# Reordered and split input loads: positional rows in two pieces, expert weights loaded per expert from the sync queue between the patch and attention traffic

A Trainium2 kernel in raw Bass, reviewed for correctness before it was run.

## The reference

~~~python
import numpy as np
import jax
import jax.numpy as jnp
def _softmax(x, axis=-1):
    return jax.nn.softmax(x, axis=axis)
def _gelu(x):
    return jax.nn.gelu(x, approximate=True)
def _silu(x):
    return jax.nn.silu(x)
def _sigmoid(x):
    return jax.nn.sigmoid(x)
def _layernorm(x, axis=-1, eps=1e-05):
    m = jnp.mean(x, axis=axis, keepdims=True)
    v = jnp.var(x, axis=axis, keepdims=True)
    return (x - m) / jnp.sqrt(v + eps)
def _scatter_add(tgt, idx, src, axis=0):
    return tgt.at[idx].add(src)
def _segment_sum(src, seg, n):
    return jax.ops.segment_sum(src, seg, n)
kernel_name = 'mk_vit_tower_d1_tok_img768_r4_48a25b'
def setup_inputs(seed: int=0):
    np.random.seed(seed)
    _w = jnp.asarray
    def _rec_inputs():
        import jax
        import jax.numpy as jnp
        _rk = jax.random.key(seed)
        x = -0.000222058 + 0.999998 * jax.random.normal(jax.random.fold_in(_rk, 1), (64, 3, 96, 96), jnp.float32)
        return x
    x = _rec_inputs()
    def _L0_tok_setup():
        import jax, jax.numpy as jnp
        import numpy as np
        from jax import lax
        HIDDEN = 192
        C_IN = 3
        PATCH = 16
        SIDE = 32
        NUM_PATCHES = SIDE * SIDE
        def _position_ids(nb_h, nb_w):
            boundaries = np.arange(1.0 / SIDE, 1.0, 1.0 / SIDE, dtype=np.float32)
            frac_h = np.arange(0.0, 1.0 - 1e-06, 1.0 / nb_h, dtype=np.float32)
            frac_w = np.arange(0.0, 1.0 - 1e-06, 1.0 / nb_w, dtype=np.float32)
            bh = np.searchsorted(boundaries, frac_h, side='right')
            bw = np.searchsorted(boundaries, frac_w, side='right')
            return jnp.asarray((bh[:, None] * SIDE + bw).reshape(-1), dtype=jnp.int32)
        key = jax.random.key(seed)
        k1, k2, k3 = jax.random.split(key, 3)
        pixel_values = jax.random.normal(k1, (32, C_IN, 128, 128), dtype=jnp.float32)
        conv_w = jax.random.normal(k2, (HIDDEN, C_IN, PATCH, PATCH), dtype=jnp.float32) * 0.02
        conv_b = jnp.zeros((HIDDEN,), dtype=jnp.float32)
        pos_table = jax.random.normal(k3, (NUM_PATCHES, HIDDEN), dtype=jnp.float32) * 0.02
        return {'pixel_values': pixel_values, 'conv_w': conv_w, 'conv_b': conv_b, 'pos_table': pos_table}
    _L0_tok_all = _L0_tok_setup()
    _L0_tok_in = {k: v for k, v in _L0_tok_all.items() if k in ('conv_w', 'conv_b', 'pos_table')}
    del _L0_tok_all
    def _L0_attn_setup():
        import jax, jax.numpy as jnp
        import numpy as np
        NHEAD = 12
        EPS = 1e-05
        def layernorm_nobias(x, gamma):
            mu = jnp.mean(x, axis=-1, keepdims=True)
            var = jnp.var(x, axis=-1, keepdims=True)
            return (x - mu) * jax.lax.rsqrt(var + EPS) * gamma
        key = jax.random.key(seed)
        ks = jax.random.split(key, 10)
        b, l, d = (4, 512, 192)
        s = d ** (-0.5)
        return {'x': jax.random.normal(ks[0], (b, l, d), jnp.float32), 'Wq': jax.random.normal(ks[1], (d, d), jnp.float32) * s, 'Wk': jax.random.normal(ks[2], (d, d), jnp.float32) * s, 'bk': jax.random.normal(ks[3], (d,), jnp.float32) * 0.02, 'Wv': jax.random.normal(ks[4], (d, d), jnp.float32) * s, 'bv': jax.random.normal(ks[5], (d,), jnp.float32) * 0.02, 'gq': jnp.ones((d,), jnp.float32), 'gk': jnp.ones((d,), jnp.float32), 'Wo': jax.random.normal(ks[6], (d, d), jnp.float32) * s, 'bo': jnp.zeros((d,), jnp.float32)}
    _L0_attn_all = _L0_attn_setup()
    _L0_attn_in = {k: v for k, v in _L0_attn_all.items() if k in ('Wq', 'Wk', 'bk', 'Wv', 'bv', 'gq', 'gk', 'Wo', 'bo')}
    del _L0_attn_all
    def _L0_ffn_setup():
        import jax, jax.numpy as jnp
        import numpy as np
        D_MODEL = 192
        D_FF = 768
        N_EXPERTS = 9
        key = jax.random.key(seed)
        ks = jax.random.split(key, 7)
        scale = 0.02
        return {'x': jax.random.normal(ks[0], (2, 256, D_MODEL), jnp.float32), 'Ws': jax.random.normal(ks[1], (D_MODEL, N_EXPERTS), jnp.float32) * scale, 'bs': jnp.zeros((N_EXPERTS,), jnp.float32), 'W1': jax.random.normal(ks[2], (N_EXPERTS, D_MODEL, D_FF), jnp.float32) * scale, 'b1': jnp.zeros((N_EXPERTS, D_FF), jnp.float32), 'W2': jax.random.normal(ks[3], (N_EXPERTS, D_FF, D_MODEL), jnp.float32) * scale, 'b2': jnp.zeros((N_EXPERTS, D_MODEL), jnp.float32)}
    _L0_ffn_all = _L0_ffn_setup()
    _L0_ffn_in = {k: v for k, v in _L0_ffn_all.items() if k in ('Ws', 'bs', 'W1', 'b1', 'W2', 'b2')}
    del _L0_ffn_all
    return {'x': x, 'L0_tok_conv_w': _L0_tok_in['conv_w'], 'L0_tok_conv_b': _L0_tok_in['conv_b'], 'L0_tok_pos_table': _L0_tok_in['pos_table'], 'L0_attn_Wq': _L0_attn_in['Wq'], 'L0_attn_Wk': _L0_attn_in['Wk'], 'L0_attn_bk': _L0_attn_in['bk'], 'L0_attn_Wv': _L0_attn_in['Wv'], 'L0_attn_bv': _L0_attn_in['bv'], 'L0_attn_gq': _L0_attn_in['gq'], 'L0_attn_gk': _L0_attn_in['gk'], 'L0_attn_Wo': _L0_attn_in['Wo'], 'L0_attn_bo': _L0_attn_in['bo'], 'L0_ffn_Ws': _L0_ffn_in['Ws'], 'L0_ffn_bs': _L0_ffn_in['bs'], 'L0_ffn_W1': _L0_ffn_in['W1'], 'L0_ffn_b1': _L0_ffn_in['b1'], 'L0_ffn_W2': _L0_ffn_in['W2'], 'L0_ffn_b2': _L0_ffn_in['b2']}
def reference(x, L0_tok_conv_w, L0_tok_conv_b, L0_tok_pos_table, L0_attn_Wq, L0_attn_Wk, L0_attn_bk, L0_attn_Wv, L0_attn_bv, L0_attn_gq, L0_attn_gk, L0_attn_Wo, L0_attn_bo, L0_ffn_Ws, L0_ffn_bs, L0_ffn_W1, L0_ffn_b1, L0_ffn_W2, L0_ffn_b2):
    import jax
    import jax.numpy as jnp
    def _L0_tok_ref(pixel_values, conv_w, conv_b, pos_table):
        import jax, jax.numpy as jnp
        import numpy as np
        from jax import lax
        HIDDEN = 192
        C_IN = 3
        PATCH = 16
        SIDE = 32
        NUM_PATCHES = SIDE * SIDE
        def _position_ids(nb_h, nb_w):
            boundaries = np.arange(1.0 / SIDE, 1.0, 1.0 / SIDE, dtype=np.float32)
            frac_h = np.arange(0.0, 1.0 - 1e-06, 1.0 / nb_h, dtype=np.float32)
            frac_w = np.arange(0.0, 1.0 - 1e-06, 1.0 / nb_w, dtype=np.float32)
            bh = np.searchsorted(boundaries, frac_h, side='right')
            bw = np.searchsorted(boundaries, frac_w, side='right')
            return jnp.asarray((bh[:, None] * SIDE + bw).reshape(-1), dtype=jnp.int32)
        B, _, H, W = pixel_values.shape
        nb_h, nb_w = (H // PATCH, W // PATCH)
        patches = lax.conv_general_dilated(pixel_values, conv_w, window_strides=(PATCH, PATCH), padding='VALID', dimension_numbers=('NCHW', 'OIHW', 'NCHW'))
        patches = patches + conv_b[None, :, None, None]
        embeddings = patches.reshape(B, HIDDEN, nb_h * nb_w).transpose(0, 2, 1)
        pos_ids = _position_ids(nb_h, nb_w)
        pos_emb = pos_table[pos_ids]
        return embeddings + pos_emb[None, :, :]
    def _L0_attn_ref(x, Wq, Wk, bk, Wv, bv, gq, gk, Wo, bo):
        import jax, jax.numpy as jnp
        import numpy as np
        NHEAD = 12
        EPS = 1e-05
        def layernorm_nobias(x, gamma):
            mu = jnp.mean(x, axis=-1, keepdims=True)
            var = jnp.var(x, axis=-1, keepdims=True)
            return (x - mu) * jax.lax.rsqrt(var + EPS) * gamma
        b, l, d = x.shape
        n = NHEAD
        hd = d // n
        scale = hd ** (-0.5)
        q = layernorm_nobias(x @ Wq.T, gq)
        k = layernorm_nobias(x @ Wk.T + bk, gk)
        v = x @ Wv.T + bv
        q = q.reshape(b, l, n, hd).transpose(0, 2, 1, 3)
        k = k.reshape(b, l, n, hd).transpose(0, 2, 1, 3)
        v = v.reshape(b, l, n, hd).transpose(0, 2, 1, 3)
        scores = jnp.einsum('bnqd,bnkd->bnqk', q, k) * scale
        attn = jax.nn.softmax(scores, axis=-2)
        o = jnp.einsum('bnqk,bnkd->bnqd', attn, v)
        o = o.transpose(0, 2, 1, 3).reshape(b, l, d)
        return o @ Wo.T + bo + x
    def _L0_ffn_ref(x, Ws, bs, W1, b1, W2, b2):
        import jax, jax.numpy as jnp
        import numpy as np
        D_MODEL = 192
        D_FF = 768
        N_EXPERTS = 9
        B, S, d = x.shape
        xt = x.reshape(-1, d)
        route_prob = jax.nn.softmax(xt @ Ws + bs, axis=-1)
        p = jnp.max(route_prob, axis=-1)
        routes = jnp.argmax(route_prob, axis=-1)
        h = jax.nn.gelu(jnp.einsum('td,edf->tef', xt, W1) + b1, approximate=False)
        out = jnp.einsum('tef,efd->ted', h, W2) + b2
        common = out[:, 0, :]
        sel = jnp.take_along_axis(out, routes[:, None, None], axis=1)[:, 0, :]
        scaling = (p / jax.lax.stop_gradient(p))[:, None]
        pe = p[:, None]
        final = jnp.where((routes == 0)[:, None], common * scaling, pe * sel + (1.0 - pe) * common)
        return final.reshape(B, S, d)
    h = _L0_tok_ref(x, L0_tok_conv_w, L0_tok_conv_b, L0_tok_pos_table)
    h = h + _L0_attn_ref(_layernorm(h, axis=-1), L0_attn_Wq, L0_attn_Wk, L0_attn_bk, L0_attn_Wv, L0_attn_bv, L0_attn_gq, L0_attn_gk, L0_attn_Wo, L0_attn_bo)
    h = h + _L0_ffn_ref(_layernorm(h, axis=-1), L0_ffn_Ws, L0_ffn_bs, L0_ffn_W1, L0_ffn_b1, L0_ffn_W2, L0_ffn_b2)
    return h
_drawn_inputs = setup_inputs
def setup_inputs(seed=0):
    import zlib
    import numpy as np
    out = dict(_drawn_inputs(seed))
    spreads = {'L0_tok_conv_b': (0.0, 0.1),
     'L0_attn_gq': (1.0, 0.554),
     'L0_attn_gk': (1.0, 0.2),
     'L0_attn_bo': (0.0, 0.1),
     'L0_ffn_bs': (0.0, 0.8),
     'L0_ffn_b1': (0.0, 0.503),
     'L0_ffn_b2': (0.0, 0.1)}
    factors = {'L0_attn_bk': 8.0, 'L0_attn_bv': 3.746, 'L0_ffn_Ws': 4.257}
    for name, (base, spread) in spreads.items():
        noise = np.random.default_rng([zlib.crc32(name.encode()), seed]).standard_normal(out[name].shape)
        drawn = base * np.exp(spread * noise) if base else spread * noise
        out[name] = jnp.asarray(drawn.astype(out[name].dtype))
    for name, factor in factors.items():
        out[name] = (out[name] * factor).astype(out[name].dtype)
    return out
~~~

## The kernel before

This version passed the check below.

Parts that the change does not touch are left out, as marked.

~~~python
from contextlib import ExitStack
import concourse.bass as bass
from concourse import mybir
F32 = mybir.dt.float32
I32 = mybir.dt.int32
ALU = mybir.AluOpType
ACT = mybir.ActivationFunctionType
AX = mybir.AxisListType
P = 128
IMAGES, CHANNELS, SIDE = 64, 3, 96
PATCH = 16
GRID = SIDE // PATCH
SEQ = GRID * GRID
TOKENS = IMAGES * SEQ
TILES = TOKENS // P
D = 192
DB = D - P
PIXELS = CHANNELS * PATCH * PATCH
KC = PIXELS // P
HEADS, HD = 12, 16
HEADS_A = P // HD
PAIRS = HEADS // 2
DFF = 768
FC = DFF // P
FH = DFF // 2
EXPERTS = 9
EPS = 1e-5
GROUPS = (TOKENS + EXPERTS * (P - 1)) // P
STEP_IMAGES = 2
STEPS = IMAGES // STEP_IMAGES
STEP_TOKENS = STEP_IMAGES * SEQ
K2 = 2 * SEQ
TE = TILES * EXPERTS
POS_TABLE_SIDE = 32
CONSTS = {}
_at = 0
for _name, _n in (("ident", P), ("before", P), ("ones", P), ("first", EXPERTS), ("thresholds", TILES),
                  ("groups", GROUPS), ("keep", TE), ("heads_a", HEADS_A), ("heads_b", HEADS - HEADS_A),
                  ("parity", 2)):
    CONSTS[_name] = (_at, _at + _n)
    _at += _n
NCONST = _at
def tile_at(i, k):
    return 2 * i + k, k % 2, i + k // 2
def vit_kernel(nc, patches, conv_w, conv_b, pos, w_qkv, w_o, gq, gk, w_router, w1, w1_rest, w2, b2, consts, out):
    packed = nc.dram_tensor("packed_tokens", (GROUPS * P, D), F32, kind="Internal").ap()
    packed_y = nc.dram_tensor("packed_outputs", (GROUPS * P, D), F32, kind="Internal").ap()
    v_dram = nc.dram_tensor("v_rows", (TOKENS, D), F32, kind="Internal").ap()
    v_by_image = v_dram.rearrange("(n k) d -> k n d", k=SEQ)
    with ExitStack() as ctx:
        def sb(name, cols, dt=F32):
            return ctx.enter_context(nc.sbuf_tensor(name, [P, cols], dt))
        def sem(name):
            return ctx.enter_context(nc.semaphore(name))
        bank = [ctx.enter_context(nc.psum_tensor(f"bank{i}", [P, 512], F32)) for i in range(8)]
        W1A = sb("W1A", EXPERTS * DFF)
        W1B = sb("W1B", EXPERTS * DFF)
        W2 = sb("W2", EXPERTS * FC * D)
        B2 = sb("B2", EXPERTS * D)
        H = sb("H", TILES * D)
        QK = sb("QK", 4 * TOKENS)
        CST = sb("CST", NCONST)
        WO = sb("WO", 2 * D)
        WR = sb("WR", 2 * EXPERTS)
        NEGHALF = sb("NEGHALF", 2)
        LOG = sb("LOG", TE)
        KEEP1 = sb("KEEP1", TILES)
        SHARE = sb("SHARE", TILES)
        SLOT = sb("SLOT", TILES, I32)
        GROUP_EXPERT = sb("GROUP_EXPERT", GROUPS, I32)
        def const(name, rows=P):
            a, b = CONSTS[name]
            return CST[0:rows, a:b]
        ARENA = sb("ARENA", 5800)
        marks = [0]
        def cut(n):
            a = marks[0]
            marks[0] += n
            assert marks[0] <= 5800
            return ARENA[:, a:a + n]
        PT = [cut(KC * P) for _ in range(2)]
        CW = cut(KC * D)
        WQKV = [cut(3 * D) for _ in range(2)]
        XN = [cut(D) for _ in range(2)]
        QKN = [cut(2 * D) for _ in range(2)]
        VST = [cut(D) for _ in range(2)]
        marks[0] = 0
        HS = cut(DFF)
        HT = cut(DFF)
        XR = [cut(D) for _ in range(2)]
        YR = [cut(D) for _ in range(2)]
        OR = [cut(2 * P) for _ in range(2)]
        GR = [cut(D) for _ in range(4)]
        OUTR = [cut(D) for _ in range(4)]
        RT = cut(8 * TE)
        XT = [sb(f"XT{i}", 2 * P) for i in range(2)]
        KR = [sb(f"KR{i}", STEP_IMAGES * HEADS * SEQ) for i in range(2)]
        SB = [sb(f"SB{i}", STEP_IMAGES * PAIRS * SEQ) for i in range(2)]
        PR = [sb(f"PR{i}", STEP_IMAGES * PAIRS * SEQ) for i in range(2)]
        V2 = [sb(f"V2{i}", STEP_IMAGES * D) for i in range(2)]
        VS = [sb(f"VS{i}", STEP_IMAGES * D) for i in range(2)]
        NP2 = STEP_IMAGES * PAIRS
        MX = sb("MX", NP2)
        SM = sb("SM", NP2)
        RC = sb("RC", NP2)
        R2 = sb("R2", 2 * NP2)
        GAIN = sb("GAIN", 4)
        GM = sb("GM", HEADS)
        STH = sb("STH", 6)
        STQK = sb("STQK", 12)
        MVH = [sb(f"MVH{i}", 2) for i in range(2)]
        MVQK = [sb(f"MVQK{i}", 4) for i in range(2)]
        RSH = [sb(f"RSH{i}", 1) for i in range(2)]
        RSQK = [sb(f"RSQK{i}", 2) for i in range(2)]
        VE = sb("VE", 3)
        CB = sb("CB", D)
        SMALL = sb("SMALL", 16 * TILES)
        SMALLE = sb("SMALLE", 8 * EXPERTS)
        GCMP = sb("GCMP", GROUPS * EXPERTS)
        QA, QB = QK[:, 0:TOKENS], QK[:, TOKENS:2 * TOKENS]
        KA, KB = QK[:, 2 * TOKENS:3 * TOKENS], QK[:, 3 * TOKENS:4 * TOKENS]
        XN2 = QK[:, 2 * TOKENS:2 * TOKENS + TILES * D]
        COMMON = QK[:, 0:2 * TOKENS].rearrange("p (g n) -> p g n", g=2)
        consts_in = sem("consts_in")
        pos_in = sem("pos_in")
        patch_w_in = sem("patch_w_in")
        mixer_w_in = sem("mixer_w_in")
        expert_w_in = sem("expert_w_in")
        patch_in = [sem(f"patch_in{i}") for i in range(2)]
        gains_ready = sem("gains_ready")
        set_up = sem("set_up")
        h_set = sem("h_set")
        conv_done = sem("conv_done")
        h_added = sem("h_added")
        h_stats = sem("h_stats")
        h_aggr = sem("h_aggr")
        h_rstd = sem("h_rstd")
# ... lines 138 to 200 left out
        def two_by_two(e, step, lags, tiles):
            last = max(lags)
            first = last + 2 + (tiles - last) % 2
            for s in range(first):
                step(0, [s - lag if s >= lag else None for lag in lags])
            with e.Fori(0, (tiles - first) // 2) as i:
                for u in range(2):
                    step(i, [first + u - lag for lag in lags])
            for s in range(tiles, tiles + last):
                step(0, [s - lag if s - lag < tiles else None for lag in lags])
        @block.sync
        def _(sp):
            sp.dma_start(PT[0], patches[0]).then_inc(patch_in[0], 16)
            sp.dma_start(CW, conv_w).then_inc(patch_w_in, 16)
            sp.dma_start(PT[1], patches[1]).then_inc(patch_in[1], 16)
            sp.dma_start(H[:], pos).then_inc(pos_in, 16)
            sp.dma_start(CB[:], conv_b).then_inc(pos_in, 16)
            sp.dma_start(CST[:], consts).then_inc(consts_in, 16)
            sp.dma_start(WQKV[0], w_qkv[0:P]).then_inc(patch_w_in, 16)
            sp.dma_start(WQKV[1][0:DB + 1], w_qkv[P:D + 1]).then_inc(patch_w_in, 16)
            for row, g in enumerate((gq, gk)):
                sp.dma_start(GAIN[:, row:row + 1], g[0:P]).then_inc(mixer_w_in, 16)
                sp.dma_start(GAIN[0:DB, 2 + row:3 + row], g[P:D]).then_inc(mixer_w_in, 16)
            def patch_step(i, ks):
                if ks[0] is not None:
                    t, par, half = tile_at(i, ks[0])
                    sp.wait_ge(conv_done, t - 1)
                    sp.dma_start(PT[par], patches[bass.ds(t, 1)].rearrange("a p n -> (a p) n")).then_inc(patch_in[par], 16)
                t, par, half = tile_at(i, ks[1])
                sp.wait_ge(v_copied, t + 1)
                sp.dma_start(v_dram[bass.ds(t * P, P)], VST[par]).then_inc(v_stored[par], 16)
            with sp.Fori(0, (TILES - 2) // 2) as i:
                for u in range(2):
                    patch_step(i, [2 + u, u])
            for u in range(2):
                patch_step(0, [None, TILES - 2 + u])
            for dst, src in ((WO[:, 0:D], w_o[0:P]), (WO[0:DB + 1, D:2 * D], w_o[P:D + 1]),
                             (WR[:, 0:EXPERTS], w_router[0:P]), (WR[0:DB + 1, EXPERTS:2 * EXPERTS], w_router[P:D + 1])):
                sp.dma_start(dst, src).then_inc(mixer_w_in, 16)
            for par in range(2):
                sp.wait_ge(v_stored[par], 16 * TILES // 2)
            def v2_load(a, par):
                for copy in range(2):
                    sp.dma_start(V2[par][copy * SEQ:copy * SEQ + SEQ, :].rearrange("p (n d) -> p n d", n=STEP_IMAGES),
                                 v_by_image[:, bass.ds(a * STEP_IMAGES, STEP_IMAGES), :]).then_inc(v2_in[par], 16)
            for a in range(2):
                v2_load(a, a)
            with sp.Fori(0, (STEPS - 2) // 2) as i:
                for u in range(2):
                    a = 2 * i + 2 + u
                    sp.wait_ge(vs_ready, a - 1)
                    v2_load(a, u)
            sp.wait_ge(scattered, 16 * TILES)
            for r in range(2):
                sp.dma_start(XR[r], packed[r * P:r * P + P]).then_inc(xr_in[r], 16)
            with sp.Fori(0, (GROUPS - 2) // 2) as i:
                for u in range(2):
                    sp.wait_ge(ffn_t_done, TILES + 2 * i + u + 1)
                    sp.dma_start(XR[u], packed[bass.ds((2 * i + u + 2) * P, P)]).then_inc(xr_in[u], 16)
                    sp.wait_ge(y_used, TILES + 2 * i + u + 1)
                    sp.dma_start(packed_y[bass.ds((2 * i + u) * P, P)], YR[u]).then_inc(y_stored[u], 16)
            for r in range(GROUPS - 2, GROUPS):
                sp.wait_ge(y_used, TILES + r + 1)
                sp.dma_start(packed_y[r * P:r * P + P], YR[r % 2]).then_inc(y_stored[r % 2], 16)
            for t in range(TILES):
# ... lines 266 to 270 left out
        def _(pe):
            ident = const("ident")
            def conv(i, k):
                t, par, half = tile_at(i, k)
                pe.wait_ge(patch_in[par], 16 * (half + 1))
                if k >= 2:
                    pe.wait_ge(h_added, t - 1)
                for c in range(KC):
                    last = pe.matmul(bank[par][:, 0:D], PT[par][:, c * P:c * P + P], CW[:, c * D:c * D + D],
                                     start=c == 0, stop=c == KC - 1)
                last.then_inc(conv_done, 1)
            def transpose_tile(src, dst):
                pe.transpose(dst[:, 0:P], src[:, 0:P], ident)
                return pe.transpose(dst[0:DB, P:2 * P], src[:, P:D], ident)
            def transpose_xn(i, k):
                t, par, half = tile_at(i, k)
# ... lines 287 to 290 left out
            def project(i, k):
# ... lines 292 to 296 left out
                pe.matmul(bank[3 + par][:, 0:2 * D], x[:, 0:P], WQKV[0][:, 0:2 * D], start=True, stop=False)
                pe.matmul(bank[3 + par][:, 0:2 * D], x[0:DB + 1, P:2 * P], WQKV[1][0:DB + 1, 0:2 * D], start=False, stop=True).then_inc(qk_done, 1)
                if k >= 1:
                    pe.wait_ge(v_copied, t)
                pe.matmul(bank[5][:, 0:D], x[:, 0:P], WQKV[0][:, 2 * D:3 * D], start=True, stop=False)
                pe.matmul(bank[5][:, 0:D], x[0:DB + 1, P:2 * P], WQKV[1][0:DB + 1, 2 * D:3 * D], start=False, stop=True).then_inc(v_done, 1)
            def transpose_qk(i, k):
                t, par, half = tile_at(i, k)
# ... lines 305 to 311 left out
                last.then_inc(qkT_done, 1)
            def patch_step(i, ks):
                for stage, k in zip((conv, transpose_qk, project, transpose_xn), ks):
                    if k is not None:
                        stage(i, k)
            pe.sem_inc(qkT_done, 2)
            pe.wait_ge(consts_in, 16)
            pe.wait_ge(patch_w_in, 48)
            pe.wait_ge(set_up, 2)
            two_by_two(pe, patch_step, (0, 4, 2, 1), TILES)
# ... lines 322 to 359 left out
            def project_o(i, k):
# ... lines 361 to 365 left out
                pe.matmul(bank[0][:, 0:D], o[:, 0:P], WO[:, 0:D], start=True, stop=False)
                pe.matmul(bank[0][:, 0:D], o[0:DB + 1, P:2 * P], WO[0:DB + 1, D:2 * D], start=False, stop=True).then_inc(w_done, 1)
            def ffn_transpose(n, par, guard):
                if guard:
                    pe.wait_ge(ffn_xt, n)
                transpose_tile(XR[par], bank[1]).then_inc(ffn_t_done, 1)
            def ffn_up(n, par, expert, guard):
                pe.wait_ge(ffn_xt, n + 1)
                x = XT[par]
                for g in range(2):
                    if guard:
                        pe.wait_ge(gelu_done, 2 * n - 1 + g)
                    pe.matmul(bank[2 + g][:, 0:FH], x[:, 0:P], W1A[:, bass.ds(expert * DFF + g * FH, FH)], start=True, stop=False)
                    pe.matmul(bank[2 + g][:, 0:FH], x[0:DB + 1, P:2 * P], W1B[0:DB + 1, bass.ds(expert * DFF + g * FH, FH)],
                              start=False, stop=True).then_inc(f1_done, 1)
            def ffn_turn(n, guard):
                if guard:
                    pe.wait_ge(ht_copied, n)
                for g in range(2):
                    pe.wait_ge(gelu_done, 2 * n + 1 + g)
                    for c in range(FC // 2):
                        last = pe.transpose(bank[4 + g][:, c * P:c * P + P], HS[:, g * FH + c * P:g * FH + c * P + P], ident)
                    last.then_inc(ht_done, 1)
            def ffn_down(n, expert, guard):
                pe.wait_ge(ht_copied, n + 1)
                if guard:
                    pe.wait_ge(y_used, n)
                for c in range(FC):
                    last = pe.matmul(bank[6][:, 0:D], HT[:, c * P:c * P + P], W2[:, bass.ds((expert * FC + c) * D, D)],
                                     start=c == 0, stop=c == FC - 1)
                last.then_inc(y_done, 1)
            def route(t, par, guard):
# ... lines 398 to 400 left out
                pe.matmul(bank[7][:, 0:EXPERTS], x[:, 0:P], WR[:, 0:EXPERTS], start=True, stop=False)
                pe.matmul(bank[7][:, 0:EXPERTS], x[0:DB + 1, P:2 * P], WR[0:DB + 1, EXPERTS:2 * EXPERTS],
                          start=False, stop=True).then_inc(router_done, 1)
            def mixer_step(i, ks):
# ... lines 405 to 408 left out
                    t, par, half = tile_at(i, kf)
                    ffn_up(t, par, 0, kf >= 1)
                    route(t, par, kf >= 1)
                if kw is not None:
                    project_o(i, kw)
                if kh is not None:
                    ffn_down(tile_at(i, kh)[0], 0, kh >= 1)
                if kt is not None:
                    t, par, half = tile_at(i, kt)
                    pe.wait_ge(xn2_ready, t + 1)
                    ffn_transpose(t, par, kt >= 1)
            pe.wait_ge(o_copied, STEPS + 2)
            pe.wait_ge(mixer_w_in, 16 * 8)
            pe.wait_ge(expert_w_in, 16 * 4)
            two_by_two(pe, mixer_step, (0, 1, 2, 3), TILES)
            pe.wait_ge(chosen, 1)
            onehot = RT[:, 0:TE]
            pe.wait_ge(h2_added, TILES)
            pe.matmul(bank[0][:, 0:TE], const("before"), onehot, start=True, stop=True)
            pe.matmul(bank[7][:, 0:TE], const("ones"), onehot, start=True, stop=True).then_inc(ranks_done, 1)
            def group_step(i, ks):
                kt, kf, kh = ks
                if kh is not None:
                    n, par, half = tile_at(i, kh)
                    ffn_turn(TILES + n, True)
                if kf is not None:
# ... lines 435 to 437 left out
                if kh is not None:
                    n, par, half = tile_at(i, kh)
                    expert = pe.value_load(GROUP_EXPERT[0:1, bass.ds(n, 1)], min_val=0, max_val=EXPERTS - 1)
                    ffn_down(TILES + n, expert, True)
                if kt is not None:
                    n, par, half = tile_at(i, kt)
                    pe.wait_ge(xr_in[par], 16 * (half + 1))
                    ffn_transpose(TILES + n, par, True)
            pe.wait_ge(groups_ready, 1)
            two_by_two(pe, group_step, (0, 1, 2), GROUPS)
        @block.scalar
        def _(act):
            def load_experts():
                act.dma_start(W1A[:], w1).then_inc(expert_w_in, 16)
                act.dma_start(W1B[0:DB + 1, :], w1_rest).then_inc(expert_w_in, 16)
                act.dma_start(W2[:], w2).then_inc(expert_w_in, 16)
                act.dma_start(B2[:], b2).then_inc(expert_w_in, 16)
            def copy_xt(src, par):
                act.activation(XT[par][:, 0:P], src[:, 0:P], ACT.Copy)
                return act.activation(XT[par][0:DB, P:2 * P], src[0:DB, P:2 * P], ACT.Copy)
            def patch_step(i, ks):
                kx, kv, kq = ks
                if kx is not None:
                    t, par, half = tile_at(i, kx)
                    act.wait_ge(xt_transposed, t + 1)
                    if kx >= 2:
                        act.wait_ge(v_done, t - 1)
                    copy_xt(bank[2], par).then_inc(xt_copied, 1)
                if kv is not None:
# ... lines 467 to 469 left out
                        act.wait_ge(v_stored[par], 16 * half)
                    act.activation(VST[par], bank[5][:, 0:D], ACT.Copy).then_inc(v_copied, 1)
                if kq is not None:
                    t, par, half = tile_at(i, kq)
                    act.wait_ge(qkT_done, t + 3)
                    qk = QK[:, :].rearrange("p (j g n) -> p j g n", j=2, g=2)
                    act.activation(qk[:, :, 0, bass.ds(t * P, P)],
                                   bank[6][:, 0:2 * P].rearrange("p (j n) -> p j n", j=2), ACT.Copy)
                    act.activation(qk[0:DB, :, 1, bass.ds(t * P, P)],
                                   bank[6][0:DB, 2 * P:4 * P].rearrange("p (j n) -> p j n", j=2), ACT.Copy).then_inc(qkT_copied, 1)
            act.sem_inc(qkT_copied, 1)
            act.sem_inc(o_copied, 2)
            act.wait_ge(patch_w_in, 48)
            act.wait_ge(consts_in, 16)
            load_experts()
            two_by_two(act, patch_step, (1, 2, 4), TILES)
            def attention_step(i, ks):
                ke, ko = ks
                if ke is not None:
                    a, par, half = tile_at(i, ke)
                    act.wait_ge(s_shifted, a + 1)
                    if ke >= 2:
                        act.wait_ge(pv_done, a - 1)
                    act.activation(PR[par][0:K2, :], SB[par][0:K2, :], ACT.Exp, scale=HD ** -0.5).then_inc(exp_done, 1)
                if ko is not None:
                    a, par, half = tile_at(i, ko)
                    act.wait_ge(pv_done, a + 1)
                    act.activation(QA[:, bass.ds(a * STEP_TOKENS, STEP_TOKENS)], bank[2 + par][:, 0:STEP_TOKENS], ACT.Copy)
                    act.activation(QB[0:DB, bass.ds(a * STEP_TOKENS, STEP_TOKENS)],
                                   bank[2 + par][0:DB, STEP_TOKENS:2 * STEP_TOKENS], ACT.Copy).then_inc(o_copied, 1)
            two_by_two(act, attention_step, (0, 2), STEPS)
            def gelu(n, guard):
                for g in range(2):
# ... lines 503 to 506 left out
            def mixer_step(i, ks):
                ko, kx, kg = ks
                if ko is not None:
# ... lines 510 to 512 left out
                    act.activation(OR[par][:, 0:P], QA[:, bass.ds(t * P, P)], ACT.Copy)
                    act.activation(OR[par][0:DB, P:2 * P], QB[0:DB, bass.ds(t * P, P)], ACT.Copy).then_inc(or_ready, 1)
                if kg is not None:
                    gelu(tile_at(i, kg)[0], kg >= 1)
                if kx is not None:
# ... lines 518 to 521 left out
                    copy_xt(bank[1], par).then_inc(ffn_xt, 1)
            act.wait_ge(o_copied, STEPS + 2)
            act.wait_ge(set_up, 4)
            two_by_two(act, mixer_step, (0, 1, 2), TILES)
# ... lines 526 to 532 left out
                    n, par, half = tile_at(i, kx)
                    act.wait_ge(ffn_t_done, TILES + n + 1)
                    act.wait_ge(f1_done, 2 * (TILES + n - 1))
                    copy_xt(bank[1], par).then_inc(ffn_xt, 1)
            two_by_two(act, group_step, (0, 1), GROUPS)
        @block.vector
        def _(dve):
            def norm(dst, src, mv, rstd):
                return dve.tensor_scalar(dst, src, mv[:, 0:1], rstd, ALU.subtract, ALU.mult)
            for par in range(2):
                dve.memset(XT[par][DB:DB + 1, P:2 * P], 1.0).then_inc(set_up, 1)
            dve.wait_ge(consts_in, 16)
            dve.wait_ge(mixer_w_in, 64)
            dve.tensor_scalar(GM[:, 0:HEADS_A], const("heads_a"), GAIN[:, 0:1], GAIN[:, 1:2], ALU.mult, ALU.mult)
            dve.tensor_scalar(GM[0:DB, HEADS_A:HEADS], const("heads_b", DB), GAIN[0:DB, 2:3], GAIN[0:DB, 3:4],
                              ALU.mult, ALU.mult).then_inc(gains_ready, 1)
            dve.wait_ge(h_set, 1)
            def patch_step(i, ks):
                kh, kn, ks_, kq = ks
                if kn is not None:
                    t, par, half = tile_at(i, kn)
                    dve.wait_ge(h_rstd, t + 1)
                    if kn >= 2:
                        dve.wait_ge(xt_transposed, t - 1)
                        dve.wait_ge(h_plus_xn, t - 1)
                    norm(XN[par], H[:, bass.ds(t * D, D)], MVH[par], RSH[par][:, 0:1]).then_inc(xn_ready, 1)
                if kq is not None:
                    t, par, half = tile_at(i, kq)
                    dve.wait_ge(qk_rstd, t + 1)
                    dve.wait_ge(qkT_done, t + 1)
                    norm(QKN[par][:, 0:D], bank[3 + par][:, 0:D], MVQK[par][:, 0:2], RSQK[par][:, 0:1])
                    norm(QKN[par][:, D:2 * D], bank[3 + par][:, D:2 * D], MVQK[par][:, 2:4], RSQK[par][:, 1:2]).then_inc(qk_normed, 1)
                if kh is not None:
                    t, par, half = tile_at(i, kh)
                    dve.wait_ge(conv_done, t + 1)
                    h = H[:, bass.ds(t * D, D)]
                    dve.tensor_tensor(h, bank[par][:, 0:D], h, ALU.add).then_inc(h_added, 1)
                if ks_ is not None:
                    t, par, half = tile_at(i, ks_)
                    dve.wait_ge(qk_done, t + 1)
                    for j in range(2):
                        last = dve.bn_stats(STQK[:, 6 * j:6 * j + 6], bank[3 + par][:, j * D:j * D + D])
                    last.then_inc(qk_stats, 1)
                if kh is not None:
                    t, par, half = tile_at(i, kh)
                    dve.wait_ge(h_added, t + 1)
                    ride(dve)
# ... lines 580 to 587 left out
                if kh is not None:
# ... lines 589 to 591 left out
                    dve.bn_aggr(MVH[par][:, :], STH[:, :]).then_inc(h_aggr, 1)
            two_by_two(dve, patch_step, (0, 1, 2, 4), TILES)
            def attention_step(i, ks):
                km, kd = ks
# ... lines 596 to 606 left out
                if km is not None:
                    a, par, half = tile_at(i, km)
                    dve.wait_ge(max_ready, a + 1)
                    dve.tensor_tensor(SB[par][0:K2, :].rearrange("p (m q) -> p m q", q=SEQ),
                                      bank[par][0:K2, 0:NP2 * SEQ].rearrange("p (m q) -> p m q", q=SEQ),
                                      MX[0:K2, :].unsqueeze(2).to_broadcast([K2, NP2, SEQ]), ALU.subtract).then_inc(s_shifted, 1)
                if kd is not None:
                    a, par, half = tile_at(i, kd)
                    dve.wait_ge(denom, 3 * a + 2)
                    dve.tensor_tensor(R2[0:K2, :].rearrange("p (m h) -> p m h", h=2),
                                      RC[0:K2, :].unsqueeze(2).to_broadcast([K2, NP2, 2]),
                                      const("parity", K2).unsqueeze(1).to_broadcast([K2, NP2, 2]), ALU.mult).then_inc(denom, 1)
                    dve.wait_ge(denom, 3 * a + 3)
                    dve.wait_ge(v2_in[par], 32 * (half + 1))
                    dve.tensor_tensor(VS[par][0:K2, :].rearrange("p (m d) -> p m d", d=HD),
                                      V2[par][0:K2, :].rearrange("p (m d) -> p m d", d=HD),
                                      R2[0:K2, :].unsqueeze(2).to_broadcast([K2, 2 * NP2, HD]), ALU.mult).then_inc(vs_ready, 1)
            two_by_two(dve, attention_step, (0, 1), STEPS)
            def take_ht(n, guard):
# ... lines 626 to 631 left out
            def mixer_step(i, ks):
# ... lines 633 to 646 left out
                if kw is not None:
                    t, par, half = tile_at(i, kw)
                    dve.wait_ge(w_done, t + 1)
                    h = H[:, bass.ds(t * D, D)]
                    dve.tensor_tensor(h, bank[0][:, 0:D], h, ALU.add).then_inc(h2_added, 1)
                    dve.wait_ge(h2_added, t + 1)
                    ride(dve)
# ... lines 654 to 657 left out
                if kh is not None:
                    t, par, half = tile_at(i, kh)
                    dve.wait_ge(y_done, t + 1)
                    dve.tensor_tensor(COMMON[:, :, bass.ds(t * (D // 2), D // 2)],
                                      bank[6][:, 0:D].rearrange("p (g n) -> p g n", g=2),
                                      B2[:, 0:D].rearrange("p (g n) -> p g n", g=2), ALU.add).then_inc(y_used, 1)
            dve.wait_ge(h_plus_xn, TILES)
            for par in range(2):
                dve.memset(OR[par][DB:DB + 1, P:2 * P], 1.0).then_inc(set_up, 1)
            two_by_two(dve, mixer_step, (0, 1, 2, 3), TILES)
            steps = [0]
# ... lines 669 to 712 left out
            then(dve.tensor_tensor(by_expert(scratch), by_expert(running)[:, :, TILES - 1].unsqueeze(2).to_broadcast([P, EXPERTS, TILES]),
                                   const("thresholds").unsqueeze(1).to_broadcast([P, EXPERTS, TILES]), ALU.is_gt))
            then(dve.reduce_sum(per_e(0), by_expert(scratch), axis=AX.X))
            then(dve.tensor_tensor_scan(per_e(1), const("ones")[:, 0:EXPERTS], per_e(0), 0.0, ALU.mult, ALU.add))
            then(dve.tensor_tensor(per_e(2), per_e(1), per_e(0), ALU.subtract))
            then(dve.tensor_scalar(per_e(3), per_e(2), float(P), None, ALU.mult))
            then(dve.tensor_tensor(by_expert(before), by_expert(before), per_e(3).unsqueeze(2).to_broadcast([P, EXPERTS, TILES]), ALU.add))
            then(dve.tensor_tensor(by_tile(scratch), bank[0][:, 0:TE].rearrange("p (t e) -> p t e", e=EXPERTS),
                                   before.rearrange("p (e t) -> p t e", t=TILES), ALU.add))
            then(dve.tensor_tensor(scratch, scratch, onehot, ALU.mult))
            then(dve.reduce_sum(top, by_tile(scratch), axis=AX.X))
            dve.tensor_copy(SLOT[:, :], top).then_inc(slots_ready, 1)
            cmp = GCMP[0:1, :].rearrange("p (g e) -> p g e", e=EXPERTS)
            then(dve.tensor_tensor(cmp, per_e(1)[0:1, :].unsqueeze(1).to_broadcast([1, GROUPS, EXPERTS]),
                                   const("groups", 1).unsqueeze(2).to_broadcast([1, GROUPS, EXPERTS]), ALU.is_le))
            then(dve.reduce_sum(SMALL[0:1, 8 * TILES:8 * TILES + GROUPS], cmp, axis=AX.X))
            dve.tensor_scalar(GROUP_EXPERT[0:1, :], SMALL[0:1, 8 * TILES:8 * TILES + GROUPS], float(EXPERTS - 1), None,
                              ALU.min).then_inc(groups_ready, 1)
            dve.wait_ge(groups_ready, 1)
            for t in range(TILES):
                last = dve.scalar_tensor_tensor(out=H[:, t * D:t * D + D].rearrange("p (g n) -> p g n", g=2),
                                                in0=COMMON[:, :, t * (D // 2):(t + 1) * (D // 2)], scalar=KEEP1[:, t:t + 1],
                                                in1=H[:, t * D:t * D + D].rearrange("p (g n) -> p g n", g=2), op0=ALU.mult, op1=ALU.add)
            then(last)
            def group_step(i, ks):
# ... lines 738 to 742 left out
                if kh >= 2:
                    dve.wait_ge(y_stored[par], 16 * half)
                dve.tensor_tensor(YR[par], bank[6][:, 0:D], B2[:, bass.ds(expert * D, D)], ALU.add).then_inc(y_used, 1)
            for n in range(2):
                group_step(0, [n])
            with dve.Fori(0, (GROUPS - 2) // 2) as i:
                for u in range(2):
                    group_step(i, [2 + u])
            for t in range(TILES):
                dve.wait_ge(gathered[t % 4], 16 * (t // 4 + 1))
                if t >= 4:
                    dve.wait_ge(out_stored[t % 4], 16 * (t // 4))
                dve.scalar_tensor_tensor(out=OUTR[t % 4], in0=GR[t % 4], scalar=SHARE[:, t:t + 1], in1=H[:, t * D:t * D + D],
                                         op0=ALU.mult, op1=ALU.add).then_inc(mixed, 1)
        @block.gpsimd
        def _(pool):
            pool.memset(NEGHALF[:, :], -0.5).then_inc(zeroed, 1)
            pool.memset(SB[0][:, 0:D], 0.0).then_inc(zeroed, 1)
            pool.wait_ge(pos_in, 32)
            pool.tensor_tensor(H[:, :].rearrange("p (t d) -> p t d", d=D), H[:, :].rearrange("p (t d) -> p t d", d=D),
                               CB[:, :].unsqueeze(1).to_broadcast([P, TILES, D]), ALU.add).then_inc(h_set, 1)
            pool.wait_ge(zeroed, 2)
            pool.dma_start(packed.rearrange("(g p) d -> p g d", p=P),
                           SB[0][:, 0:D].unsqueeze(1).to_broadcast([P, GROUPS, D])).then_inc(packed_zeroed, 16)
            def patch_step(i, ks):
                kh, kq, kx = ks
                if kh is not None:
                    t, par, half = tile_at(i, kh)
                    if kh >= 1:
                        pool.wait_ge(h_rstd, t)
                    pool.wait_ge(h_aggr, t + 1)
                    ride(pool)
                    pool.tensor_scalar(VE[:, 0:1], MVH[par][:, 1:2], EPS, None, ALU.add).then_inc(ve_h, 1)
                if kq is not None:
                    t, par, half = tile_at(i, kq)
                    if kq >= 1:
                        pool.wait_ge(qk_rstd, t)
                    pool.wait_ge(qk_aggr, t + 1)
                    ride(pool)
                    pool.tensor_scalar(VE[:, 1:3], MVQK[par].rearrange("p (j s) -> p j s", s=2)[:, :, 1], EPS, None, ALU.add).then_inc(ve_qk, 1)
                if kh is not None:
                    t, par, half = tile_at(i, kh)
# ... lines 785 to 790 left out
                if kx is not None:
                    t, par, half = tile_at(i, kx)
                    pool.wait_ge(xn_ready, t + 1)
                    h = H[:, bass.ds(t * D, D)]
                    pool.tensor_tensor(h, h, XN[par], ALU.add).then_inc(h_plus_xn, 1)
            two_by_two(pool, patch_step, (0, 2, 1), TILES)
            pool.wait_ge(gains_ready, 1)
            pool.wait_ge(qkT_copied, TILES + 1)
            pool.wait_ge(packed_zeroed, 16)
            def spread(a, par, guard):
# ... lines 801 to 803 left out
                for n in range(STEP_IMAGES):
                    pool.tensor_tensor(KR[par][:, n * width:(n + 1) * width].rearrange("p (h q) -> p h q", q=SEQ),
                                       KA[:, bass.ds(a * STEP_TOKENS + n * SEQ, SEQ)].unsqueeze(1).to_broadcast([P, HEADS_A, SEQ]),
                                       GM[:, 0:HEADS_A].unsqueeze(2).to_broadcast([P, HEADS_A, SEQ]), ALU.mult)
                base, hb = STEP_IMAGES * width, HEADS - HEADS_A
                for n in range(STEP_IMAGES):
                    last = pool.tensor_tensor(KR[par][0:DB, base + n * hb * SEQ:base + (n + 1) * hb * SEQ].rearrange("p (h q) -> p h q", q=SEQ),
                                              KB[0:DB, bass.ds(a * STEP_TOKENS + n * SEQ, SEQ)].unsqueeze(1).to_broadcast([DB, hb, SEQ]),
                                              GM[0:DB, HEADS_A:HEADS].unsqueeze(2).to_broadcast([DB, hb, SEQ]), ALU.mult)
                last.then_inc(kr_ready, 1)
            for a in range(2):
# ... lines 815 to 818 left out
            def mixer_step(i, ks):
                kh, kx = ks
                if kh is not None:
# ... lines 822 to 825 left out
                    ride(pool)
                    pool.tensor_scalar(VE[:, 0:1], MVH[par][:, 1:2], EPS, None, ALU.add).then_inc(ve_h, 1)
                    pool.wait_ge(ve_h, TILES + t + 1)
                    pool.tensor_tensor(RSH[par][:, :], VE[:, 0:1], NEGHALF[:, 0:1], ALU.pow).then_inc(h2_rstd, 1)
# ... lines 830 to 846 left out
def _consts(np):
# ... lines 848 to 857 left out
    put("keep", np.tile(np.arange(TILES) > 0, EXPERTS))
# ... lines 859 to 867 left out
def kernel(**inputs):
# ... lines 869 to 880 left out
    pos = np.tile(pos, (IMAGES, 1)).reshape(TILES, P, D).transpose(1, 0, 2).reshape(P, TILES * D)
    w1 = g["L0_ffn_W1"].transpose(1, 0, 2).reshape(D, EXPERTS * DFF)
    arrays = {
        "patches": x,
        "conv_w": g["L0_tok_conv_w"].reshape(D, KC, P).transpose(2, 1, 0).reshape(P, KC * D),
        "conv_b": np.tile(g["L0_tok_conv_b"], (P, 1)),
# ... lines 887 to 895 left out
        "b2": np.tile(g["L0_ffn_b2"].reshape(1, -1), (P, 1)),
# ... lines 897 to 900 left out
    args = [nc.dram_tensor(k, v.shape, F32, kind="ExternalInput").ap() for k, v in arrays.items()]
    out = nc.dram_tensor("out", (TOKENS, D), F32, kind="ExternalOutput").ap()
# ... lines 903 to 906 left out
~~~

## The change

The change lets the first tiles start sooner. Only the first three tiles of positional rows are loaded up front, and the rest of `H` and the gains follow once the first two patch tiles have been consumed. The bulk expert weights leave the scalar queue and are loaded per expert inside the sync engine's patch and attention loops, so that they fill spare DMA time without delaying critical loads. Patch tiles are also requested two tiles further ahead of the V stores.

~~~diff
--- before.py
+++ after.py
@@ -26,8 +26,9 @@
 EXPERTS = 9
 EPS = 1e-5
 GROUPS = (TOKENS + EXPERTS * (P - 1)) // P
 STEP_IMAGES = 2
+FIRST_ROWS = 3
 STEPS = IMAGES // STEP_IMAGES
 STEP_TOKENS = STEP_IMAGES * SEQ
 K2 = 2 * SEQ
 TE = TILES * EXPERTS
@@ -121,9 +122,10 @@
         KA, KB = QK[:, 2 * TOKENS:3 * TOKENS], QK[:, 3 * TOKENS:4 * TOKENS]
         XN2 = QK[:, 2 * TOKENS:2 * TOKENS + TILES * D]
         COMMON = QK[:, 0:2 * TOKENS].rearrange("p (g n) -> p g n", g=2)
         consts_in = sem("consts_in")
-        pos_in = sem("pos_in")
+        pos_in = [sem(f"pos_in{i}") for i in range(2)]
+        gains_in = sem("gains_in")
         patch_w_in = sem("patch_w_in")
         mixer_w_in = sem("mixer_w_in")
         expert_w_in = sem("expert_w_in")
         patch_in = [sem(f"patch_in{i}") for i in range(2)]
@@ -209,32 +211,44 @@
             for s in range(tiles, tiles + last):
                 step(0, [s - lag if s - lag < tiles else None for lag in lags])
         @block.sync
         def _(sp):
+            def h_rows(t0, t1):
+                return slice(t0 * D, t1 * D)
             sp.dma_start(PT[0], patches[0]).then_inc(patch_in[0], 16)
             sp.dma_start(CW, conv_w).then_inc(patch_w_in, 16)
             sp.dma_start(PT[1], patches[1]).then_inc(patch_in[1], 16)
-            sp.dma_start(H[:], pos).then_inc(pos_in, 16)
-            sp.dma_start(CB[:], conv_b).then_inc(pos_in, 16)
+            sp.dma_start(CB[:], conv_b).then_inc(pos_in[0], 16)
+            sp.dma_start(H[:, h_rows(0, FIRST_ROWS)], pos[:, h_rows(0, FIRST_ROWS)]).then_inc(pos_in[0], 16)
             sp.dma_start(CST[:], consts).then_inc(consts_in, 16)
             sp.dma_start(WQKV[0], w_qkv[0:P]).then_inc(patch_w_in, 16)
             sp.dma_start(WQKV[1][0:DB + 1], w_qkv[P:D + 1]).then_inc(patch_w_in, 16)
-            for row, g in enumerate((gq, gk)):
-                sp.dma_start(GAIN[:, row:row + 1], g[0:P]).then_inc(mixer_w_in, 16)
-                sp.dma_start(GAIN[0:DB, 2 + row:3 + row], g[P:D]).then_inc(mixer_w_in, 16)
-            def patch_step(i, ks):
-                if ks[0] is not None:
-                    t, par, half = tile_at(i, ks[0])
-                    sp.wait_ge(conv_done, t - 1)
-                    sp.dma_start(PT[par], patches[bass.ds(t, 1)].rearrange("a p n -> (a p) n")).then_inc(patch_in[par], 16)
-                t, par, half = tile_at(i, ks[1])
+            def load_patch(t, par):
+                sp.wait_ge(conv_done, t - 1)
+                sp.dma_start(PT[par], patches[bass.ds(t, 1)].rearrange("a p n -> (a p) n")).then_inc(patch_in[par], 16)
+            def store_v(t, par):
                 sp.wait_ge(v_copied, t + 1)
                 sp.dma_start(v_dram[bass.ds(t * P, P)], VST[par]).then_inc(v_stored[par], 16)
-            with sp.Fori(0, (TILES - 2) // 2) as i:
+            def load_up(e):
+                cols = bass.ds(e * DFF, DFF)
+                sp.dma_start(W1A[:, cols], w1[:, cols]).then_inc(expert_w_in, 16)
+                sp.dma_start(W1B[0:DB + 1, cols], w1_rest[:, cols]).then_inc(expert_w_in, 16)
+            def load_down(e):
+                cols = bass.ds(e * FC * D, FC * D)
+                sp.dma_start(W2[:, cols], w2[:, cols]).then_inc(expert_w_in, 16)
+            for t in range(2, 4):
+                load_patch(t, t % 2)
+            sp.dma_start(H[:, h_rows(FIRST_ROWS, TILES)], pos[:, h_rows(FIRST_ROWS, TILES)]).then_inc(pos_in[1], 16)
+            for row, g in enumerate((gq, gk)):
+                sp.dma_start(GAIN[:, row:row + 1], g[0:P]).then_inc(gains_in, 16)
+                sp.dma_start(GAIN[0:DB, 2 + row:3 + row], g[P:D]).then_inc(gains_in, 16)
+            with sp.Fori(0, (TILES - 4) // 2) as i:
                 for u in range(2):
-                    patch_step(i, [2 + u, u])
-            for u in range(2):
-                patch_step(0, [None, TILES - 2 + u])
+                    load_patch(2 * i + 4 + u, u)
+                    store_v(2 * i + u, u)
+                load_up(i)
+            for t in range(TILES - 4, TILES):
+                store_v(t, t % 2)
             for dst, src in ((WO[:, 0:D], w_o[0:P]), (WO[0:DB + 1, D:2 * D], w_o[P:D + 1]),
                              (WR[:, 0:EXPERTS], w_router[0:P]), (WR[0:DB + 1, EXPERTS:2 * EXPERTS], w_router[P:D + 1])):
                 sp.dma_start(dst, src).then_inc(mixer_w_in, 16)
             for par in range(2):
@@ -244,13 +258,21 @@
                     sp.dma_start(V2[par][copy * SEQ:copy * SEQ + SEQ, :].rearrange("p (n d) -> p n d", n=STEP_IMAGES),
                                  v_by_image[:, bass.ds(a * STEP_IMAGES, STEP_IMAGES), :]).then_inc(v2_in[par], 16)
             for a in range(2):
                 v2_load(a, a)
-            with sp.Fori(0, (STEPS - 2) // 2) as i:
+            for e in range((TILES - 4) // 2, EXPERTS):
+                load_up(e)
+            sp.dma_start(B2[:], b2).then_inc(expert_w_in, 16)
+            def v2_next(i):
                 for u in range(2):
                     a = 2 * i + 2 + u
                     sp.wait_ge(vs_ready, a - 1)
                     v2_load(a, u)
+            with sp.Fori(0, EXPERTS) as i:
+                v2_next(i)
+                load_down(i)
+            with sp.Fori(EXPERTS, (STEPS - 2) // 2) as i:
+                v2_next(i)
             sp.wait_ge(scattered, 16 * TILES)
             for r in range(2):
                 sp.dma_start(XR[r], packed[r * P:r * P + P]).then_inc(xr_in[r], 16)
             with sp.Fori(0, (GROUPS - 2) // 2) as i:
@@ -417,10 +439,10 @@
                     t, par, half = tile_at(i, kt)
                     pe.wait_ge(xn2_ready, t + 1)
                     ffn_transpose(t, par, kt >= 1)
             pe.wait_ge(o_copied, STEPS + 2)
-            pe.wait_ge(mixer_w_in, 16 * 8)
-            pe.wait_ge(expert_w_in, 16 * 4)
+            pe.wait_ge(mixer_w_in, 16 * 4)
+            pe.wait_ge(expert_w_in, 16 * (3 * EXPERTS + 1))
             two_by_two(pe, mixer_step, (0, 1, 2, 3), TILES)
             pe.wait_ge(chosen, 1)
             onehot = RT[:, 0:TE]
             pe.wait_ge(h2_added, TILES)
@@ -446,13 +468,8 @@
             pe.wait_ge(groups_ready, 1)
             two_by_two(pe, group_step, (0, 1, 2), GROUPS)
         @block.scalar
         def _(act):
-            def load_experts():
-                act.dma_start(W1A[:], w1).then_inc(expert_w_in, 16)
-                act.dma_start(W1B[0:DB + 1, :], w1_rest).then_inc(expert_w_in, 16)
-                act.dma_start(W2[:], w2).then_inc(expert_w_in, 16)
-                act.dma_start(B2[:], b2).then_inc(expert_w_in, 16)
             def copy_xt(src, par):
                 act.activation(XT[par][:, 0:P], src[:, 0:P], ACT.Copy)
                 return act.activation(XT[par][0:DB, P:2 * P], src[0:DB, P:2 * P], ACT.Copy)
             def patch_step(i, ks):
@@ -478,11 +495,8 @@
                     act.activation(qk[0:DB, :, 1, bass.ds(t * P, P)],
                                    bank[6][0:DB, 2 * P:4 * P].rearrange("p (j n) -> p j n", j=2), ACT.Copy).then_inc(qkT_copied, 1)
             act.sem_inc(qkT_copied, 1)
             act.sem_inc(o_copied, 2)
-            act.wait_ge(patch_w_in, 48)
-            act.wait_ge(consts_in, 16)
-            load_experts()
             two_by_two(act, patch_step, (1, 2, 4), TILES)
             def attention_step(i, ks):
                 ke, ko = ks
                 if ke is not None:
@@ -541,9 +555,9 @@
                 return dve.tensor_scalar(dst, src, mv[:, 0:1], rstd, ALU.subtract, ALU.mult)
             for par in range(2):
                 dve.memset(XT[par][DB:DB + 1, P:2 * P], 1.0).then_inc(set_up, 1)
             dve.wait_ge(consts_in, 16)
-            dve.wait_ge(mixer_w_in, 64)
+            dve.wait_ge(gains_in, 64)
             dve.tensor_scalar(GM[:, 0:HEADS_A], const("heads_a"), GAIN[:, 0:1], GAIN[:, 1:2], ALU.mult, ALU.mult)
             dve.tensor_scalar(GM[0:DB, HEADS_A:HEADS], const("heads_b", DB), GAIN[0:DB, 2:3], GAIN[0:DB, 3:4],
                               ALU.mult, ALU.mult).then_inc(gains_ready, 1)
             dve.wait_ge(h_set, 1)
@@ -563,8 +577,10 @@
                     norm(QKN[par][:, 0:D], bank[3 + par][:, 0:D], MVQK[par][:, 0:2], RSQK[par][:, 0:1])
                     norm(QKN[par][:, D:2 * D], bank[3 + par][:, D:2 * D], MVQK[par][:, 2:4], RSQK[par][:, 1:2]).then_inc(qk_normed, 1)
                 if kh is not None:
                     t, par, half = tile_at(i, kh)
+                    if kh == FIRST_ROWS:
+                        dve.wait_ge(h_set, 2)
                     dve.wait_ge(conv_done, t + 1)
                     h = H[:, bass.ds(t * D, D)]
                     dve.tensor_tensor(h, bank[par][:, 0:D], h, ALU.add).then_inc(h_added, 1)
                 if ks_ is not None:
@@ -757,16 +773,21 @@
         @block.gpsimd
         def _(pool):
             pool.memset(NEGHALF[:, :], -0.5).then_inc(zeroed, 1)
             pool.memset(SB[0][:, 0:D], 0.0).then_inc(zeroed, 1)
-            pool.wait_ge(pos_in, 32)
-            pool.tensor_tensor(H[:, :].rearrange("p (t d) -> p t d", d=D), H[:, :].rearrange("p (t d) -> p t d", d=D),
-                               CB[:, :].unsqueeze(1).to_broadcast([P, TILES, D]), ALU.add).then_inc(h_set, 1)
+            def add_bias(t0, t1):
+                h = H[:, t0 * D:t1 * D].rearrange("p (t d) -> p t d", d=D)
+                pool.tensor_tensor(h, h, CB[:, :].unsqueeze(1).to_broadcast([P, t1 - t0, D]), ALU.add).then_inc(h_set, 1)
+            pool.wait_ge(pos_in[0], 32)
+            add_bias(0, FIRST_ROWS)
             pool.wait_ge(zeroed, 2)
             pool.dma_start(packed.rearrange("(g p) d -> p g d", p=P),
                            SB[0][:, 0:D].unsqueeze(1).to_broadcast([P, GROUPS, D])).then_inc(packed_zeroed, 16)
             def patch_step(i, ks):
                 kh, kq, kx = ks
+                if kh == 1:
+                    pool.wait_ge(pos_in[1], 16)
+                    add_bias(FIRST_ROWS, TILES)
                 if kh is not None:
                     t, par, half = tile_at(i, kh)
                     if kh >= 1:
                         pool.wait_ge(h_rstd, t)
~~~

## The check

The check is the build for the chip, then a run in the instruction-level simulator with its race detector on. The run must end, and the outputs must be finite and agree with the reference within bounds. The ways it can end:

A. it passes
B. a data race: two accesses to the same memory (SBUF, PSUM or DRAM) that nothing orders, a PSUM bank conflict among them
C. a semaphore race: a wait that different increments can meet, or an increment or clear that is not ordered with a wait and can change what the wait sees
D. deadlock or hang: instructions wait on each other for ever, whether the build finds the cycle, the simulator stops, or the run times out
E. NaN or inf turns up in an output or on the way
F. wrong values: finite, but they differ from the reference by more than the check allows
G. a read of memory that was never written or still holds another tile's data, or an access out of bounds
H. the build refuses the kernel: no space, an operand or instruction that the hardware rules do not allow, or a check of the builder such as low-precision accumulation
I. the chip stops the program with an error

## The review, before the run

The numbers used below are TILES = 18, STEPS = 32, EXPERTS = 9 and FIRST_ROWS = 3.

**Start-up cycle.** The gains and the rest of `H` are now issued behind `load_patch(2)` and `load_patch(3)`, which wait for `conv_done` of 1 and 2.
- PE runs conv(0) in step 0. In step 1 it runs conv(1) before `transpose_xn(0)`, the first stage that needs DVE.
- Those two convs need only `consts_in`, `patch_w_in` 48, `set_up` 2 and the first two patch loads. All the loads are issued earlier, and DVE does its memsets before its first wait.
- So `conv_done` reaches 2 without the gains, DVE gets `gains_in` 64 from four DMAs, and there is no cycle.

**H in two pieces.** Pool adds the bias to columns 0:576 after `pos_in[0]` reaches 32, which is CB plus the first rows.
- DVE's `wait_ge(h_set, 1)` covers tiles 0 to 2. `if kh == FIRST_ROWS: dve.wait_ge(h_set, 2)` guards tile 3.
- The test is on a Python integer. DVE's largest lag is 4, so its prologue runs s = 0..5 and the loop uses kh = 6, 7. The wait is emitted once, before tile 3.
- For Pool the prologue runs s = 0..3, so `kh == 1` is also emitted once, and the loop uses 4, 5.
- The second add waits for `pos_in[1]` 16. Its columns 576:3456 are disjoint from what DVE touches until `h_set` is 2.
- Both `h_set` increments come from Pool. The second follows Pool's wait on `h_aggr` 1, which DVE raises only after passing `h_set` 1, so the increments cannot be confused.

**Patch loads and V stores.** The prologue loads tiles 2 and 3. Seven trips load 4..17 and store 0..13, and the tail stores 14..17.
- Each load into `PT[par]` waits for `conv_done` t-1, so conv(t-2) has finished reading.
- With the longer lead, SP waits for conv(t+2) before it issues `store_v(t)`. By PE step t+2, PE has needed only `v_copied` up to t-1, hence stores up to t-4. These are already issued, so there is no deadlock.
- `v_stored[par]` still totals 9 × 16, which is the wait before the V2 loads.

**Expert weights.** `load_up(i)` covers experts 0..6 in the loop and 7, 8 afterwards, giving 18 DMAs. `load_down(i)` gives 9 and B2 one.
- The total is 28 × 16 = 448, which matches `16 * (3 * EXPERTS + 1)`. The wait needs every increment, so completion order is irrelevant.
- `v2_in` already reaches 512, so 448 is no new range.
- Slices `e * DFF` and `e * FC * D` match the layouts PE reads.
- No other tensor shares W1A, W1B, W2 or B2. DVE reads B2 only after `y_done`, behind PE's wait.
- SP issues the last `load_down` after `vs_ready` 18, which depends only on attention.

**V2 loop split.** `Fori(0, 9)` gives a = 2..19 and `Fori(9, 15)` gives a = 20..31. `vs_ready` a-1 still protects `V2[par]`.

**mixer_w_in.** The gains moved out, leaving four DMAs against a wait of 64.

**Scalar engine.** Its removed waits protected nothing it reads. `copy_xt` waits on `xt_transposed`, and PE has waited on the weights and constants. The ARENA reuse of VST by RT is still ordered through `v_stored`, `v2_in` and DVE.

**Numerics.** The same additions are made in the same order per element. No shape or dtype changes.

**Least trusted place.** `sp.dma_start(W1A[:, cols], w1[:, cols])` in a loop has register offsets on both the SBUF and the DRAM side. The visible older DMAs move only the DRAM side. The offset is along the free dimension, dim 0 stays the partition, and each run is contiguous and in bounds (at most 7 × 768 of 6912 columns in the loop). The Trainium skill page "DMA: Bandwidth & Descriptors" gives the SBUF base its own entry in the DGE table, which suggests register-held SBUF addresses are ordinary. A builder restriction remains the main residual risk.

Chances: A 87%, B 2%, C 2%, D 3%, E 0.5%, F 1%, G 1%, H 3%, I 0.5%.

Forecast: A

## The result

The version passed the check.

## Which parts matter

Each of these was run through the same check:

- the change without its part at lines 221 to 253 (from `for row, g in enumerate((gq, gk)):`) of the kernel before: deadlocked ("DeadlockException: Deadlock detected! / simulate(): machine quiescent with 16 timeline(s) still parked — deadlock: /   core 0 I-1751: parked on SemWait { wait: SyncWait { sync_type: semaphore, id: 119, ant_name: Some("xt_transposed"), wait_mode: sem_ge_imm, wait_value: Some(1), wait_reg: None }, receive_overhead_ns: 8 }")
- the change without its part at lines 421 to 454 (from `pe.wait_ge(mixer_w_in, 16 * 8)`) of the kernel before: deadlocked ("DeadlockException: Deadlock detected! / simulate(): machine quiescent with 17 timeline(s) still parked — deadlock: /   core 0 I-2029: parked on SemWait { wait: SyncWait { sync_type: semaphore, id: 154, ant_name: Some("ffn_t_done"), wait_mode: sem_ge_imm, wait_value: Some(1), wait_reg: None }, receive_overhead_ns: 8 }")

## Why

The version passed. The two runs with a part left out bear on two of the semaphore totals, `gains_in` and `mixer_w_in`. The other points below rest on reading the code.

**Gains and mixer weights.** The four gain loads now increment `gains_in`, and DVE waits with `dve.wait_ge(gains_in, 64)` before its patch loop.
- The first run kept the old sync code for gains, patch loads and V2, so nothing incremented `gains_in`. DVE's wait stands in its code before the first `xn_ready`, so DVE stopped there.
- PE's transposes then had no input. The printed waiter on `xt_transposed` 1 is a consequence: in the code shown it is the scalar engine's first patch wait.
- That run also lacked the second `H` load and the expert loads. DVE stops before either matters.

**PE's wait before the mixer.** Only four loads (`WO` twice, `WR` twice) still increment `mixer_w_in`, so it ends at 64.
- The second run kept `pe.wait_ge(mixer_w_in, 16 * 8)`. That wait precedes PE's first `ffn_transpose`, which raises `ffn_t_done`. No further increment exists, so a waiter on `ffn_t_done` 1 parked for ever. That waiter is probably the scalar engine's mixer step, whose wait is among the lines left out.
- The stale `expert_w_in` wait of 64 comes after that stop, so the run does not test it. Alone it could be met by the increments of a few of the 28 loads, so that wait would not order PE's weight reads after the rest (not run).

**Expert count.** Seven loop trips and experts 7 and 8 give 18 up-projection loads. The attention loop gives nine down-projection loads, and `B2` one. The total is 28 × 16 = 448, which equals `16 * (3 * EXPERTS + 1)`. Because the wait needs every increment, the order of completion does not matter.

**`H` in two pieces.** Pool waits for `pos_in[0]` 32, which is all that semaphore ever receives, and then adds the bias to tiles 0 to 2. The second piece has its own semaphore and its own `h_set` increment.
- DVE reaches tile 3 only through `if kh == FIRST_ROWS: dve.wait_ge(h_set, 2)`. The prologue of `two_by_two` covers steps 0 to 5 on DVE and 0 to 3 on Pool, so each test is true once, in the prologue.
- On DVE `kh` is a Python integer from 0 to 7 in the prologue and the loop body. A `FIRST_ROWS` of 6 or 7 would put the wait inside the loop; from 8 to 17 the test would never be true and the guard would be lost (not run).
- One shared `pos_in` would make the wait of 32 rest on the order in which the loads complete, since the first two convolutions do not need `H` (not run).

**Start-up order.** `load_patch(2)` and `load_patch(3)` wait for `conv_done` 1 and 2 ahead of the gains. PE issues both convolutions before its first `transpose_xn`, so neither needs DVE's patch loop. A third `load_patch` ahead of the gains would be different: the third convolution waits for `h_added` 1, which lies behind DVE's gains wait, so `load_patch(4)` placed there would close a cycle (not run).

**Patch buffers and V stores.** A load of tile t waits for `conv_done` t-1, so convolution t-2 has left `PT[par]`. In the loop, `store_v(t)` follows the wait for convolution t+2. By then PE has needed V copies only through tile t-2, whose stores were issued earlier.

The evidence does not settle the `h_set`, `pos_in` or lead-distance arguments by experiment, and no timing is shown.

## On a chip

The simulator pass does not show whether the reordered loads start the kernel sooner on a chip, or whether the single sync queue delays the expert weights until PE has to wait for them. Nothing shown settles this; the Trainium skill's "DMA: Bandwidth & Descriptors" says that DMAs from all issuing engines share the same 16 DMA engines, so moving the loads off the scalar queue adds no bandwidth.

## The review in hindsight

The forecast was right. The steps that decided it were the totals per semaphore, "The total is 28 × 16 = 448" and "leaving four DMAs against a wait of 64", and the start-up argument that "`conv_done` reaches 2 without the gains". The second run agrees with the `mixer_w_in` total: with the old wait of 128 the kernel deadlocks. The first confirms that DVE's gains wait is a real gate.

The point that `if kh == FIRST_ROWS` is tested on a Python integer, with prologue lengths worked out for both engines, closed the place where the guard could have vanished.

The place named as least trusted, the register offset on the SBUF side of the weight loads, caused no trouble. One omission is small: the review did not say how close the start-up order is to a cycle, although a third `load_patch` placed ahead of the gains would have closed one (not run).

## What to carry to other kernels

When loads are moved between queues or split, recount every semaphore they touch, over all loop trips, and change the producers and every waiter together; in both runs here a half-applied recount ended in deadlock. The parked instruction a tool prints first may only be downstream, so look for a semaphore whose total falls short of a wait. Where a load is moved behind a wait on another engine, follow that engine's code order to see that it gets there without needing the load. Give pieces that can be in flight together separate semaphores, as the Trainium skill's "DMA: Bandwidth & Descriptors" advises, or check that the wait needs the full total of every load that can be in flight on the shared one.
